# A change to a kernel

A Trainium2 kernel in raw Bass. Each change is traced through the code before it is run; then its result is given, and at the end why.

## The inputs

From the reference program:

~~~python
kernel_name = 'mk_vit_tower_cls_d1_tok_img1024_r4_720e75'
~~~

The reference program's inputs, by name, type and shape:

~~~text
x: float32 [32, 3, 96, 96]
cls_tok: float32 [1, 1, 256]
L0_tok_W: float32 [256, 768]
L0_tok_b: float32 [256]
L0_tok_pos_embd: float32 [1, 36, 256]
L0_attn_Wq: float32 [256, 256]
L0_attn_Wk: float32 [256, 256]
L0_attn_Wv: float32 [256, 256]
L0_attn_Wo: float32 [256, 256]
L0_attn_Wg1: float32 [256, 16]
L0_attn_Wg2: float32 [16, 256]
L0_attn_ln_w: float32 [256]
L0_attn_ln_b: float32 [256]
L0_ffn_gate_weight: float32 [32, 256]
L0_ffn_gate_bias: float32 [32]
L0_ffn_w_gate: float32 [32, 256, 128]
L0_ffn_w_up: float32 [32, 256, 128]
L0_ffn_w_down: float32 [32, 128, 256]
L0_ffn_shared_w_gate: float32 [256, 128]
L0_ffn_shared_w_up: float32 [256, 128]
L0_ffn_shared_w_down: float32 [128, 256]
L0_ffn_anchor_w_gate: float32 [16, 256, 64]
L0_ffn_anchor_w_up: float32 [16, 256, 64]
L0_ffn_anchor_w_down: float32 [16, 64, 256]
~~~

## The kernel

This version passes the check below. Parts that the changes do not touch are left out, as marked.

~~~python
from contextlib import ExitStack
import numpy as np
import concourse.bass as bass
from concourse import mybir
F32 = mybir.dt.float32
I32 = mybir.dt.int32
U32 = mybir.dt.uint32
ALU = mybir.AluOpType
ACT = mybir.ActivationFunctionType
AX = mybir.AxisListType
P = 128
D = 256
KC = D // P
IMAGES, PATCHES = 32, 36
SEQ = PATCHES + 1
TOKENS = IMAGES * SEQ
PC = 3 * 16 * 16 // P
HEADS, HD = 16, 16
TT = 3 * SEQ
TP = 112
TILES = [TT] * (IMAGES // 3) + [IMAGES % 3 * SEQ]
NT = len(TILES)
BLOCKS = [[0, 1], [2, 3], [4, 5], [6, 7], [8, 9], [10]]
# ... lines 24 to 26 left out
FIRST = [tiles[0] * TT for tiles in BLOCKS]
# ... lines 28 to 30 left out
EXPERTS, GROUPS, TOPK = 32, 4, 6
GE = EXPERTS // GROUPS
ANCHORS = 16
LISTS = EXPERTS + ANCHORS
CHOICES = TOPK + 1
RANKED = EXPERTS + 2
TAKEN = 2.0 ** 100
ROUTED_SCALE, ANCHOR_ALPHA = 0.2, 0.1
HIDDEN, ANCHOR_HIDDEN = P, P // 2
UP_COLS, ANCHOR_UP_COLS = KC * 2 * HIDDEN, KC * 2 * ANCHOR_HIDDEN
WX, ANCHOR_WX = UP_COLS + D, ANCHOR_UP_COLS + D
ANCHOR_COLS = ANCHORS * ANCHOR_WX
# ... lines 43 to 58 stand in the diff
def build(nc, pt, wt, posr, brow, wqkv, wo, wg1, wg2, lnwb, gwt, gbias, sgu, sd, wx,
          ident_c, cmask_c, turn_c, parity_c, cs_c, before_c, small_c, out):
    with ExitStack() as ctx:
        def sb(name, shape, dt=F32):
            return ctx.enter_context(nc.sbuf_tensor(name, shape, dt))
        def sem(name):
            return ctx.enter_context(nc.semaphore(name))
        W = sb("W", [P, W_COLS])
# ... lines 67 to 105 left out
        bias_rt = sb("bias_rt", [P, EXPERTS])
        w_sgu = sb("w_sgu", [P, KC, D])
        w_sd = sb("w_sd", [P, D])
        ident = sb("ident", [P, P])
        causal = sb("causal", [TT, TT])
        turn = sb("turn", [P, P])
        parity = sb("parity", [P, 2])
# ... lines 113 to 125 stand in the diff
        e_sb = sb("e_sb", [P, 2 * HEADS * TT])
        energy = e_sb[:, :].rearrange("p (u h t) -> p u h t", u=2, h=HEADS)
        stats = sb("stats", [P, 2, 6])
        mv = sb("mv", [P, 3, 2, 2])
        nwt = sb("nwt", [P, 4, 3, 2])
        nwt_i = nwt[:, :, :, :].bitcast(I32)
        sig = sb("sig", [P, 2, EXPERTS])
# ... lines 133 to 143 left out
        base = sb("base", [P, LISTS])
        warm = sb("warm", [P, 1])
        least = sb("least", [P, 2 * GROUPS])
        fifth = sb("fifth", [P, 2])
        magic = sb("magic", [P, 3, 2])
        rnk = sb("rnk", [P, 2, LISTS])
# ... lines 150 to 164 stand in the diff
            at[0] += n
            assert at[0] <= 2 * HEADS * TT
            return v
        G = later(4 * ROW).rearrange("p (u r) -> p u r", u=4)
        GT = later(2 * D).rearrange("p (u k s) -> p u k s", u=2, k=KC)
        S = later(2 * P).rearrange("p (u s) -> p u s", u=2)
# ... lines 171 to 184 stand in the diff
        emb_ps, h_emb, ln_ok, xn_ok, xnT_ps, xnT_ok = (sem("emb_ps"), sem("h_emb"), sem("ln_ok"), sem("xn_ok"),
                                                        sem("xnT_ps"), sem("xnT_ok"))
        qk_ps, qk_ok, v_ps, v_ok, wg_ps, wg_ok = (sem("qk_ps"), sem("qk_ok"), sem("v_ps"), sem("v_ok"), sem("wg_ps"),
                                                  sem("wg_ok"))
        gate_ps, gate_ok, rot_ps, rope_ok, qh_ok = sem("gate_ps"), sem("gate_ok"), sem("rot_ps"), sem("rope_ok"), sem("qh_ok")
        en_ps, en_ok, av_ps, og_ok, sq_ok = sem("en_ps"), sem("en_ok"), sem("av_ps"), sem("og_ok"), sem("sq_ok")
        wo_ps, h2_ok, x2_ok, x2T_ps, x2T_ok = (sem("wo_ps"), sem("h2_ok"), sem("x2_ok"), sem("x2T_ps"), sem("x2T_ok"))
        rt_ps, rt_ok, ch_ok, ch_done, rank_ps, slot_ok = (sem("rt_ps"), sem("rt_ok"), sem("ch_ok"), sem("ch_done"),
                                                          sem("rank_ps"), sem("slot_ok"))
        su_ps, ss_ok, sh_ok, sd_ps, hs_ok = sem("su_ps"), sem("ss_ok"), sem("sh_ok"), sem("sd_ps"), sem("hs_ok")
        wide_ok, fold_ps, bias_ok, fold_ok = sem("wide_ok"), sem("fold_ps"), sem("bias_ok"), sem("fold_ok")
        dchain = sem("dchain")
        ini, ini_d = sem("ini"), sem("ini_d")
        scat, scat_anchor, empty = sem("scat"), sem("scat_anchor"), sem("empty")
        cols_ok, table_ps, table_ok = sem("cols_ok"), sem("table_ps"), sem("table_ok")
        g_ld = [sem(f"g_ld{u}") for u in range(4)]
# ... lines 201 to 227 stand in the diff
        def patch_view(b):
            lo = PC * FIRST[b]
            return patches[:, lo:lo + PC * SIZES[b]].rearrange("p (c t) -> p c t", c=PC)
        def load_chunk(eng, c):
            n = SIZES[0]
            eng.dma_start(w_patch[:, c, :], wt[:, c, :]).then_inc(chunk[c], 16)
            eng.dma_start(patches[:, c * n:(c + 1) * n], pt[:, c * n:(c + 1) * n]).then_inc(chunk[c], 16)
# ... lines 235 to 243 left out
        def _(sp):
            for c in range(0, PC, 2):
                load_chunk(sp, c)
            for dst, src in ((posb, posr), (brow_sb, brow)):
                sp.dma_start(dst[:, :], src).then_inc(ld["first"], 16)
            for dst, src in ((w_g1, wg1), (w_g2, wg2)):
                sp.dma_start(dst[:, :], src).then_inc(ld["gates"], 16)
            for dst, src in ((ident, ident_c), (small, small_c)):
                sp.dma_start(dst[:, :], src).then_inc(ld["consts"], 16)
            def load_patches(b):
                lo = PC * FIRST[b]
                sp.dma_start(patches[:, lo:lo + PC * SIZES[b]], pt[:, lo:lo + PC * SIZES[b]]).then_inc(ld[f"patch{b}"], 16)
            load_patches(1)
            sp.dma_start(w_qkv[:, :, :], wqkv).then_inc(ld["consts"], 16)
            for dst, src in ((turn, turn_c), (parity, parity_c)):
                sp.dma_start(dst[:, :], src).then_inc(ld["consts"], 16)
            sp.dma_start(cossin[:, :, :], cs_c).then_inc(ld["consts"], 16)
            for dst, src in ((w_o, wo), (ln_wb, lnwb), (w_route, gwt), (w_sgu, sgu)):
                sp.dma_start(dst[:, :, :], src).then_inc(ld["rest"], 16)
            for dst, src in ((causal, cmask_c), (before, before_c), (bias_rt, gbias), (w_sd, sd)):
                sp.dma_start(dst[:, :], src).then_inc(ld["rest"], 16)
            for b in range(2, NB):
                load_patches(b)
# ... lines 267 to 276 stand in the diff
            sp.wait_ge(h2_ok, NT)
            for p in range(LATE_PIECES):
                width = -(-(late[2] - late[1]) // LATE_PIECES)
                lo = late[1] + p * width
                hi = min(lo + width, late[2])
                sp.dma_start(W[:, lo:hi], wx[:, lo:hi]).then_inc(ld["late1"], 16)
# ... lines 283 to 290 stand in the diff
                    sp.wait_ge(meta_ok, i - 3)
                else:
                    sp.wait_ge(av_ps, NT)
                row = entry(mybir.EngineType.SP, 1, i, DUMMY_ROW)
# ... lines 295 to 305 stand in the diff
                sp.dma_start(out_v[:, lo:hi, :], h[0:TP, lo:hi, :]).then_inc(out_st, 16)
            sp.wait_ge(out_st, 16 * len(PIECES[-1]))
# ... lines 308 to 321 stand in the diff
                    pool.indirect_dma_start(rows_d, bass.IndirectOffsetOnAxis(ap=slot[0:n, t, j:j + 1], axis=0),
                                            xrow[0:n, t, :], None).then_inc(done, 16)
            half = CHOICES // 2 + 1
            for b, tiles in enumerate(BLOCKS[:-1]):
                pool.wait_ge(slot_ok, b + 1)
                for t in tiles:
                    scatter(t, [0], scat_anchor)
                for t in tiles:
                    scatter(t, range(1, half if t == NT - 2 else CHOICES), scat)
            pool.wait_ge(slot_ok, NB)
# ... lines 332 to 344 stand in the diff
                t, at = BLOCKS[b][i], i * TT
                if b and lo == 0:
                    pe.wait_ge(ld[f"patch{b}"], 16)
                if i == 0 and b and lo == 0:
# ... lines 349 to 358 left out
            def fold():
                pe.wait_ge(ld["rest"], 16 * 8)
                pe.wait_ge(ini, 5)
# ... lines 362 to 368 left out
            def normed_transposes(b):
# ... lines 370 to 372 left out
                for t in BLOCKS[b]:
                    i, at = within(b, t)
# ... lines 375 to 378 left out
            def project_heads(b):
                n = SIZES[b]
                pe.wait_ge(xnT_ok, b + 1)
                for half in range(2):
                    for c in range(KC):
                        lo = half * D + c * P
# ... lines 385 to 388 left out
            def project_values(b):
                for t in BLOCKS[b]:
                    i, at = within(b, t)
# ... lines 392 to 495 left out
            def shared_up(b):
# ... lines 497 to 501 left out
                elif b < 4:
                    pe.wait_ge(en_ok, 4 * NT)
# ... lines 504 to 510 left out
            def shared_down(b):
# ... lines 512 to 516 left out
                for t in BLOCKS[b]:
                    (i, at), n = within(b, t), TILES[t]
                    m = pe.matmul(down_bank(b)[0:n, i * D:(i + 1) * D], s_hid[:, b % 2, at:at + n], w_sd[:, :],
                                  start=True, stop=True)
# ... lines 521 to 529 stand in the diff
                if j == -1:
                    embed(0, 0)
                    embed(0, 1)
                    gate_weights()
# ... lines 534 to 604 left out
            pe.wait_ge(table_ok, 1)
            pe.wait_ge(hs_ok, NB)
            def turn_rows(i, u):
                pe.wait_ge(g_ld[u % 4], (i - u % 4) * 4 + 16)
# ... lines 609 to 643 stand in the diff
                load_chunk(act, c)
            def widen():
                act.wait_ge(ld["rest"], 16 * 8)
                act.wait_ge(ini, 5)
                for k in range(KC):
                    act.activation(w_ow[:, k, :], w_o[:, k, :], ACT.Copy, scale=ln_wb[:, k, 0:1])
# ... lines 650 to 652 left out
            def fold_bias():
                act.wait_ge(fold_ps, 1)
                act.copy(bias_o[:, :], B[3][:, 0:D]).then_inc(bias_ok, 1)
            def normal(dst, src, t, b, w, done):
                n, i = TILES[t], t - BLOCKS[b][0]
                act.activation(dst, src, ACT.Identity, scale=nwt[0:n, 1, w, i:i + 1], bias=nwt[0:n, 3, w, i:i + 1]).then_inc(done, 1)
# ... lines 659 to 664 left out
            def normed_copy(b):
                act.wait_ge(xnT_ps, b + 1)
                act.copy(xnT[:, :, 0:SIZES[b]], two_chunks(B[1], SIZES[b])).then_inc(xnT_ok, 1)
            def qkv_copies(b):
# ... lines 669 to 673 left out
                for t in BLOCKS[b]:
# ... lines 675 to 677 left out
                    act.copy(v_pad[0:n, i, :, 2 * HD:3 * HD], of_pair[:, :, 1, :]).then_inc(v_ok, 1)
            def gate_tanh(b):
                act.wait_ge(gate_ps, b + 1)
                act.activation(gate_th[:, :, 0:SIZES[b]], two_chunks(B[2], SIZES[b]), ACT.Tanh, scale=0.5).then_inc(gate_ok, 1)
            def split_heads(b):
                act.wait_ge(rope_ok, b + 1)
                for odd in range(2):
                    m = act.activation(q_two[:, odd, :, 0:SIZES[b]], qk[:, 0:KC, 0:SIZES[b]], ACT.Copy,
                                       scale=parity[:, odd:odd + 1])
# ... lines 687 to 694 left out
            def second_copy(b):
                act.wait_ge(x2T_ps, b + 1)
                act.copy(x2T[:, :, FIRST[b]:FIRST[b] + SIZES[b]], two_chunks(B[1], SIZES[b])).then_inc(x2T_ok, 1)
# ... lines 698 to 708 left out
            act.wait_ge(ini, 1)
            act.activation(warm[:, :], ones[:, 0:1], ACT.Silu)
            act.wait_ge(wg_ps, 1)
            act.copy(w_gate[:, :, :].rearrange("p k d -> p (k d)"), B[2][:, 0:KC * D]).then_inc(wg_ok, 1)
            for j in range(0, NB + 1):
                _, ahead, mid, last = stage(j)
# ... lines 715 to 745 left out
            def list_weights(i, anchor):
                size = ANCHOR_WX if anchor else WX
                top = (ANCHOR_COLS if anchor else W_COLS) - size
                return W[:, bass.ds(entry(mybir.EngineType.Activation, 0, i, top), size)]
# ... lines 750 to 782 stand in the diff
            def mark(ins):
                count[0] += 1
                ins.then_inc(dchain, 1)
                return count[0]
            def until(n):
                dve.wait_ge(dchain, n)
            def step(ins):
                until(mark(ins))
# ... lines 791 to 817 left out
            def norms(ahead):
                if ahead is not None:
                    dve.wait_ge(xn_ok, BLOCKS[ahead][-1] + 1)
# ... lines 821 to 823 left out
                dve.scalar_tensor_tensor(nwt[:, 3, 1:3, :], mv[:, 1:3, :, 0], -1.0, nwt[:, 1, 1:3, :],
                                         ALU.mult, ALU.mult).then_inc(ln_ok, 1)
            def choose_eight(b):
# ... lines 827 to 831 left out
                ahead, tie = cmp[0:n, 0, 0:k], cmp[0:n, 1, 0:k]
                dve.wait_ge(rt_ok, b + 1)
                step(dve.tensor_tensor(sct, s, bias_rt[0:n, :].unsqueeze(1).to_broadcast([n, k, EXPERTS]), ALU.add))
                for g in range(GROUPS * k):
                    lo = g % GROUPS * GE
# ... lines 837 to 859 left out
            def take_experts(b):
                k, n = len(BLOCKS[b]), TT
                dve.scalar_tensor_tensor(chosen[0:n, 0:k, 0:EXPERTS], swept[0:n, 0:k, 0:EXPERTS], TAKEN,
                                         ones[0:n, 0:k * EXPERTS].rearrange("p (k e) -> p k e", k=k), ALU.is_equal, ALU.mult)
                return mark(dve.tensor_tensor(ai[0:n, 0:k], ti[0:n, 0:k, 2], unit[0:n, 0:k], ALU.logical_shift_right))
            def anchor_number(b):
                k, n = len(BLOCKS[b]), TT
                return mark(dve.tensor_copy(group_of[0:n, 0:k], ai[0:n, 0:k]))
# ... lines 868 to 874 stand in the diff
                dve.wait_ge(ch_ok, b + 1)
                return mark(dve.tensor_tensor(xrow[0:n, t0:t0 + k, D:D + EXPERTS], chosen[0:n, 0:k, 0:EXPERTS],
                                              sig[0:n, 0:k, :], ALU.mult))
            def weight_sums(b):
                t0, k, n = BLOCKS[b][0], len(BLOCKS[b]), TT
                return mark(dve.reduce_sum(wsum[0:n, 0, 0:k], xrow[0:n, t0:t0 + k, D:D + EXPERTS], axis=AX.X))
# ... lines 881 to 886 left out
            def weights(b):
                t0, k, n = BLOCKS[b][0], len(BLOCKS[b]), TT
                w = xrow[0:n, t0:t0 + k, D:D + EXPERTS]
                dve.tensor_tensor(w, w, wsum[0:n, 1, 0:k].unsqueeze(2).to_broadcast([n, k, EXPERTS]),
                                  ALU.mult).then_inc(ch_done, 1)
# ... lines 892 to 946 left out
            def place(b):
# ... lines 948 to 957 left out
                dve.scalar_tensor_tensor(slot[0:TT, t0:t0 + k, :], top_slots[0:TT, 0:k, :], -1.0,
                                         ones[0:TT, 0:8 * k].rearrange("p (k e) -> p k e", k=k),
                                         ALU.add, ALU.mult).then_inc(slot_ok, 1)
                dve.wait_ge(slot_ok, b + 1)
            def embedded(b):
                dve.wait_ge(emb_ps, b + 1)
                t0, k, n = BLOCKS[b][0], len(BLOCKS[b]), TILES[BLOCKS[b][0]]
                dve.tensor_tensor(h[0:n, t0:t0 + k, :], B[0][0:n, 0:k * D].rearrange("p (k d) -> p k d", k=k),
                                  posb[0:n, :].unsqueeze(1).to_broadcast([n, k, D]), ALU.add).then_inc(h_emb, 1)
# ... lines 967 to 975 left out
            def rope(b):
# ... lines 977 to 988 left out
                dve.tensor_tensor(qk[:, :, 0:n], qk[:, :, 0:n], rp[:, :, 0:n], ALU.add).then_inc(rope_ok, 1)
                dve.wait_ge(rope_ok, b + 1)
            def mask_energy(b, t):
                i, n = t - BLOCKS[b][0], TILES[t]
                for r in range(STRIPS):
                    dve.wait_ge(en_ps, 4 * t + r + 1)
                    dve.tensor_tensor(energy[0:n, i, 4 * r:4 * r + 4, 0:n],
                                      B[4 + r][0:n, 0:4 * n].rearrange("p (h t) -> p h t", h=4),
                                      causal[0:n, 0:n].unsqueeze(1).to_broadcast([n, 4, n]),
                                      ALU.mult).then_inc(en_ok, 1)
            def apply_gate(b):
# ... lines 1000 to 1002 left out
                dve.scalar_tensor_tensor(og[:, :, 0:n], gate_th[:, :, 0:n], 1.0,
                                         B[2][:, 0:KC * BT].rearrange("p (c t) -> p c t", c=KC)[:, :, 0:n],
                                         ALU.add, ALU.mult).then_inc(og_ok, 1)
# ... lines 1006 to 1018 left out
            def add_attention(b):
                for t in BLOCKS[b]:
                    i, n = t - BLOCKS[b][0], TILES[t]
                    dve.scalar_tensor_tensor(h[0:n, t, :], B[3 + 4 * i][0:n, 0:D], nwt[0:n, 1, 0, i:i + 1], h[0:n, t, :],
                                             ALU.mult, ALU.add).then_inc(h2_ok, 1)
# ... lines 1024 to 1031 left out
            def shared_mult(b):
# ... lines 1033 to 1036 left out
                dve.tensor_tensor(s_hid[:, b % 2, 0:n], s_gate[:, b % 2, 0:n], up_bank(b)[:, BT:BT + n],
                                  ALU.mult).then_inc(sh_ok, 1)
            def shared_add(b):
# ... lines 1040 to 1042 left out
                dve.tensor_tensor(rows, down_bank(b)[0:n, 0:k * D].rearrange("p (k d) -> p k d", k=k), rows, ALU.add).then_inc(hs_ok, 1)
# ... lines 1044 to 1060 left out
            dve.wait_ge(ini, 5)
            step(dve.tensor_tensor(posb[:, :], posb[:, :], brow_sb[:, :], ALU.add))
            for j in range(-1, NB + 1):
                coming, ahead, mid, last = stage(j)
# ... lines 1065 to 1100 left out
                if 0 < j < NB:
                    norms(ahead)
                if ahead is not None and j > 0:
                    add_bias(ahead)
            shared_mult(2)
# ... lines 1106 to 1174 stand in the diff
                    m = dve.tensor_tensor(h[0:TP, lo:hi, :], h[0:TP, lo:hi, :], sums[:, c, lo:hi, :], ALU.add)
                    if c == CH - 1:
                        m.then_inc(fin_ok, 1)
                if c < CH - 1:
                    step(m)
def host_layout(a):
# ... lines 1181 to 1190 left out
    def lists(gate, up, down):
        n, _, hidden = gate.shape
# ... lines 1193 to 1208 left out
def constants():
    tok = np.arange(TT)
    img, pos = tok // SEQ, tok % SEQ
    causal = ((img[:, None] == img[None]) & (pos[None] >= pos[:, None])).astype(np.float32)
    inv = (1.0 / np.float32(10000.0) ** (np.arange(0, HD, 2, dtype=np.float32) / np.float32(HD))).astype(np.float32)
    ang = np.arange(SEQ).astype(np.float32)[:, None] * inv[None]
    cos, sin = np.cos(ang).T, np.sin(ang).T
    cs = np.stack([np.concatenate([cos, cos], 0), np.concatenate([-sin, sin], 0)], 1)
    cs = np.tile(cs, (P // HD, 1, 1))
    row = np.arange(P)
# ... lines 1219 to 1231 stand in the diff
    import concourse.bacc as bacc
    from concourse.bass_utils import run_bass_kernel_spmd
    nc = bacc.Bacc("TRN2", target_bir_lowering=False, num_devices=1)
    arrays, args = {}, {}
    for name, a in {**host_layout(inputs), **constants()}.items():
# ... lines 1237 to 1243 stand in the diff
    return rows[:TOKENS].reshape(IMAGES, SEQ, D)
~~~

## The check

Each version is built for the chip and then run in the instruction-level simulator with its race detector on. The run must end, and the outputs must be finite and agree with the reference within bounds. A version can fail by a data race, a semaphore race, a deadlock, NaN or inf, wrong values, a read of memory that it has not written, or a refusal by the build. The simulator fills memory that was never written with NaN and refuses most reads of bytes that still belong to an earlier tile. The race detector takes semaphore waits and drains, with what follows from them, as order. Queue order serves between TensorE's matmuls and transposes, except in the row-tile case below; on another engine it does not order a compute instruction's write after an earlier compute instruction's read, whatever the distance. It also counts as data races, when nothing orders them, two engines on one PSUM bank and 32-partition quadrant, reads included; two matmuls from different row tiles of one tiling mode into one bank and quadrant; and two Pool instructions in which different Q7 cores both read or both write the same 16 partitions, the cores being counted from each operand's start partition. A wait on an engine's compute instruction covers its earlier compute instructions. Most reads of SBUF or PSUM bytes last written under another tensor's name are refused, padding included.

## Change 1, to the kernel above

~~~diff
--- before.py
+++ after.py
@@ -43,16 +43,37 @@
 W_COLS = EXPERTS * WX + ANCHOR_COLS
 LIST_ROWS = TOKENS
 DUMMY_ROW = LISTS * LIST_ROWS
-ROW = D + LISTS + 1
+ALPHA_COL, TOKEN_COL = D + EXPERTS, D + EXPERTS + 1
+ROW = TOKEN_COL + 1
 ROUTED_TILES = (TOKENS * TOPK + EXPERTS * (P - 1)) // P
-ANCHOR_TILES = (TOKENS + ANCHORS * (P - 1)) // P
+ANCHOR_PACKED = -(-TOKENS // P)
+ANCHOR_TILES = ANCHOR_PACKED + ANCHORS - 1
 XT = ROUTED_TILES + ANCHOR_TILES
 CH = 4
-FILL_ROW = NT * TP
-SUM_ROWS = 11 * P
+RING = D + 1
+SUM_ROWS = NT * TP
+SPARE_ROW = SUM_ROWS + 16
+SUMS = SPARE_ROW + 2 * 96
+LEAD, BODY, TURNS = 12, 12, 8
+FIRST_ROUTED = 9
+def is_anchor(i):
+    return 0 <= i < FIRST_ROUTED or (LEAD <= i < LEAD + BODY * TURNS and (i - LEAD) % BODY in (2, 8))
+def anchors_before(i):
+    return sum(is_anchor(k) for k in range(i))
+def routed_before(i):
+    return i - anchors_before(i)
+def adds_before(i):
+    return sum(not is_anchor(k) for k in range(i % CH, i, CH))
+def in_turn(fn, u, j):
+    return fn(u) if j is None else j * (fn(u + BODY) - fn(u)) + (2 * fn(u) - fn(u + BODY))
 EARLY_COLS = 19482
+TRI4 = 3 * LISTS
+SMALL = TRI4 + 20
 PIECES = [[(0, NT)], [(0, NT)], [(0, 6), (6, NT)], [(0, 4), (4, 7), (7, 9), (9, 10), (10, NT)]]
-assert FILL_ROW + P <= SUM_ROWS
+LAST_CHAINS = [1, 2, 3, 0]
+assert SUMS % 96 == 0 and SUMS >= SPARE_ROW + P
+assert sum(is_anchor(i) for i in range(XT)) == ANCHOR_TILES
+assert not any(is_anchor(i) for i in range(FIRST_ROUTED, LEAD + 2)) and is_anchor(FIRST_ROUTED - 1)
 LATE_PIECES = 10
 BIG = 3.0e38
 assert CH == 4 == len(PIECES) and XT % CH == 0
@@ -113,13 +134,15 @@
         cossin = sb("cossin", [P, 2, SEQ])
         before = sb("before", [P, P])
         ones = sb("ones", [P, P])
-        small = sb("small", [P, 3 * LISTS + 16 + 2])
-        iota_l, base0, tri4, pcol = (small[:, 0:LISTS], small[:, LISTS:2 * LISTS],
-                                     small[:, 2 * LISTS:2 * LISTS + 16], small[:, 2 * LISTS + 16:2 * LISTS + 17])
-        w_start = small[:, 2 * LISTS + 17:3 * LISTS + 17]
+        small = sb("small", [P, SMALL])
+        of_lists = small[:, 0:3 * LISTS].rearrange("p (q l) -> p q l", q=3)
+        iota_a, base0, tri4 = small[:, LISTS:LISTS + ANCHORS], small[:, 2 * LISTS:3 * LISTS], small[:, TRI4:TRI4 + 16]
+        pcol, number, of_anchor, spare_row = (small[:, TRI4 + 16 + q:TRI4 + 17 + q] for q in range(4))
+        ring = sb("ring", [P, ANCHOR_PACKED * RING])
         h = sb("h", [P, NT, D])
         xrow = sb("xrow", [P, NT, ROW])
-        xrow_i = xrow[:, :, :].bitcast(I32)
+        token_row = sb("token_row", [P, NT + 1], I32)
+        spare = sb("spare", [P, 2, ANCHOR_PACKED])
         x2T = sb("x2T", [P, KC, TOKENS])
         s_gate = sb("s_gate", [P, 2, BT])
         s_hid = sb("s_hid", [P, 2, BT])
@@ -150,15 +173,12 @@
         claimed = sb("claimed", [P, 2, LISTS])
         top_slots = sb("top_slots", [P, 2, 8])
         slot = sb("slot", [P, NT, 8], I32)
-        dups = sb("dups", [P, P])
         wsum = sb("wsum", [P, 2, 2])
-        cnt_i = sb("cnt_i", [P, LISTS], I32)
-        tabf = sb("tabf", [P, 6, LISTS])
-        tcol = sb("tcol", [P, 8])
-        table = sb("table", [1, 3, P], I32)
-        fresh = sb("fresh", [P, P])
+        cnt_i = sb("cnt_i", [P, 2, LISTS], I32)
+        tcol = sb("tcol", [P, 16])
+        table = sb("table", [1, 4, P], I32)
+        valid = turn
         padrow = sb("padrow", [P, ROW])
-        padrow_i = padrow[:, :].bitcast(I32)
         at = [0]
         def later(n):
             v = e_sb[:, at[0]:at[0] + n]
@@ -171,14 +191,16 @@
         H = later(2 * P).rearrange("p (u s) -> p u s", u=2)
         UPW = sb("UPW", [P, 2, UP_COLS])
         Y = later(4 * D).rearrange("p (u s) -> p u s", u=4)
-        G_i = G.bitcast(I32)
+        tabf = e_sb[:, 0:18 * LISTS].rearrange("p (q l) -> p q l", q=18)
+        edges = later(2 * P).rearrange("p (u s) -> p u s", u=2)
         wcol = sb("wcol", [P, XT])
         tok_of = sb("tok_of", [P, XT], I32)
         tok = sb("tok", [P, CH], I32)
+        tok_anchor = sb("tok_anchor", [P, ANCHOR_PACKED], I32)
         sums = W[0:TP, 0:CH * NT * D].rearrange("p (c t d) -> p c t d", c=CH, t=NT)
         B = [ctx.enter_context(nc.psum_tensor(f"B{i}", [P, 512], F32)) for i in range(8)]
         rows_d = nc.dram_tensor("rows_d", [DUMMY_ROW + P, ROW], F32).ap()
-        sums_d = [nc.dram_tensor(f"sums{c}_d", [SUM_ROWS, D], F32).ap() for c in range(CH)]
+        sums_d = [nc.dram_tensor(f"sums{c}_d", [SUMS, D], F32).ap() for c in range(CH)]
         ld = {n: sem(f"ld_{n}") for n in ["first", "gates", "consts", "rest", "lists", "late0", "late1"] +
               [f"patch{b}" for b in range(1, NB)]}
         chunk = [sem(f"chunk{c}") for c in range(PC)]
@@ -201,27 +223,18 @@
         T_ps, gt_ok, U_ps, silu_ok, H_ok, upw_ok, D_ps, Y_ok = (
             sem("T_ps"), sem("gt_ok"), sem("U_ps"), sem("silu_ok"), sem("H_ok"), sem("upw_ok"), sem("D_ps"), sem("Y_ok"))
         added = [sem(f"added{c}") for c in range(CH)]
-        meta_ok = sem("meta_ok")
+        meta_ok, acc_ok, tok_ok, ring_ok, ids_ok = sem("meta_ok"), sem("acc_ok"), sem("tok_ok"), sem("ring_ok"), sem("ids_ok")
         fin_ld = [[sem(f"fin_ld{c}_{q}") for q in range(len(PIECES[c]))] for c in range(CH)]
         fin_ok, out_st = sem("fin_ok"), sem("out_st")
         block = ctx.enter_context(nc.Block())
-        def is_anchor(i, anchor):
-            return i < ANCHOR_TILES if isinstance(i, int) else anchor
         def groups(eng, body):
-            def straight(lo, hi):
-                for i in range(lo, hi):
-                    body(i, i, i < ANCHOR_TILES)
-            def loop(lo, hi, anchor):
-                with eng.Fori(lo // 4, hi // 4) as j:
-                    for u in range(4):
-                        body(4 * j + u, u + 4, anchor)
-            last_anchor = (ANCHOR_TILES - 2) // 4 * 4
-            first_routed = -(-(ANCHOR_TILES + 1) // 4) * 4
-            straight(0, 4)
-            loop(4, last_anchor, True)
-            straight(last_anchor, first_routed)
-            loop(first_routed, XT - 4, False)
-            straight(XT - 4, XT)
+            for i in range(LEAD):
+                body(i, i, None)
+            with eng.Fori(1, TURNS + 1) as j:
+                for q in range(BODY):
+                    body(BODY * j + q, LEAD + q, j)
+            for i in range(LEAD + BODY * TURNS, XT):
+                body(i, i, None)
         def entry(engine, q, i, top):
             return nc.values_load(table[0:1, q, bass.ds(i, 1)], engines=(engine,), min_val=0, max_val=top,
                                   skip_runtime_bounds_check_because="the table is computed within these bounds")
@@ -267,10 +280,13 @@
             sp.wait_ge(ini, 5)
             sp.dma_start(rows_d[0:DUMMY_ROW, :].rearrange("(l r) n -> r l n", r=LIST_ROWS)[0:P, :, :],
                          padrow[:, :].unsqueeze(1).to_broadcast([P, LISTS, ROW])).then_inc(empty, 16)
+            lo = EXPERTS * LIST_ROWS - P
+            sp.dma_start(rows_d[lo:lo + ANCHORS * LIST_ROWS, :].rearrange("(l r) n -> r l n", r=LIST_ROWS)[0:P, :, :],
+                         padrow[:, :].unsqueeze(1).to_broadcast([P, ANCHORS, ROW])).then_inc(empty, 16)
             sp.dma_start(W[:, 0:late[0]], wx[:, 0:late[0]]).then_inc(ld["lists"], 16)
             for c in range(CH):
-                sp.dma_start(sums_d[c].rearrange("(a p) n -> p a n", p=P),
-                             padrow[:, 0:D].unsqueeze(1).to_broadcast([P, SUM_ROWS // P, D])).then_inc(ini_d, 16)
+                sp.dma_start(sums_d[c].rearrange("(p a) n -> p a n", p=96),
+                             padrow[0:96, 0:D].unsqueeze(1).to_broadcast([96, SUMS // 96, D])).then_inc(ini_d, 16)
             sp.dma_start(rows_d[DUMMY_ROW:DUMMY_ROW + P, :], padrow[:, :]).then_inc(ini_d, 16)
             sp.wait_ge(h_emb, NB)
             sp.dma_start(W[:, late[0]:late[1]], wx[:, late[0]:late[1]]).then_inc(ld["late0"], 16)
@@ -283,8 +299,8 @@
             sp.wait_ge(scat_anchor, 16 * NT)
             sp.wait_ge(ini_d, 16 * (CH + 1))
             sp.wait_ge(table_ok, 1)
-            def load_rows(i, u, anchor):
-                if isinstance(i, int) and i == ANCHOR_TILES:
+            def load_rows(i, u, j):
+                if isinstance(i, int) and i == FIRST_ROUTED:
                     sp.wait_ge(scat, 16 * NT * TOPK)
                 if not isinstance(i, int) or i >= 4:
                     sp.wait_ge(T_ps, i - 3)
@@ -295,11 +311,11 @@
                 sp.dma_start(G[:, u % 4, :], rows_d[bass.ds(row, P), :]).then_inc(g_ld[u % 4], 16)
             groups(sp, load_rows)
             sp.wait_ge(D_ps, XT)
-            for c in range(CH):
-                sp.wait_ge(added[c], 16 * (XT // CH))
-                by_partition = sums_d[c][0:FILL_ROW, :].rearrange("(p t) n -> p t n", t=NT)
-                for q, (lo, hi) in enumerate(PIECES[c]):
-                    sp.dma_start(sums[:, c, lo:hi, :], by_partition[:, lo:hi, :]).then_inc(fin_ld[c][q], 16)
+            for k, c in enumerate(LAST_CHAINS):
+                sp.wait_ge(added[c], 16 * (adds_before(XT + c) + (ANCHOR_PACKED if k == CH - 1 else 0)))
+                by_partition = sums_d[c][1:SUM_ROWS + 1, :].rearrange("(p t) n -> p t n", t=NT)
+                for q, (lo, hi) in enumerate(PIECES[k]):
+                    sp.dma_start(sums[:, k, lo:hi, :], by_partition[:, lo:hi, :]).then_inc(fin_ld[k][q], 16)
             out_v = out.rearrange("(p t) n -> p t n", t=NT)
             for q, (lo, hi) in enumerate(PIECES[-1]):
                 sp.wait_ge(fin_ok, q + 1)
@@ -308,14 +324,18 @@
         @block.gpsimd
         def _(pool):
             pool.memset(ones[:, :], 1.0).then_inc(ini, 1)
-            pool.memset(padrow[:, 0:ROW - 1], 0.0)
-            pool.iota(padrow_i[:, ROW - 1:ROW], pattern=[[0, 1]], base=FILL_ROW, channel_multiplier=1).then_inc(ini, 1)
-            pool.memset(xrow[:, :, D + EXPERTS:D + LISTS], ANCHOR_ALPHA)
-            pool.iota(xrow_i[:, :, ROW - 1], pattern=[[1, NT]], base=0, channel_multiplier=NT).then_inc(ini, 1)
+            pool.memset(padrow[:, 0:TOKEN_COL], 0.0)
+            pool.memset(xrow[:, :, ALPHA_COL:TOKEN_COL], ANCHOR_ALPHA)
+            pool.iota(token_row[:, 0:NT], pattern=[[1, NT]], base=1, channel_multiplier=NT)
+            pool.iota(token_row[:, NT:NT + 1], pattern=[[0, 1]], base=SPARE_ROW, channel_multiplier=1).then_inc(ids_ok, 1)
+            pool.wait_ge(ids_ok, 1)
+            pool.tensor_copy(padrow[:, TOKEN_COL:ROW], token_row[:, NT:NT + 1]).then_inc(ini, 1)
+            pool.tensor_copy(xrow[:, :, TOKEN_COL], token_row[:, 0:NT]).then_inc(ini, 1)
             pool.memset(h[:, :, :], 0.0).then_inc(ini, 1)
             pool.memset(v_pad[:, :, :, :], 0.0).then_inc(ini, 1)
+            pool.memset(ring[:, :], 0.0).then_inc(ring_ok, 1)
             pool.wait_ge(ini, 5)
-            pool.wait_ge(empty, 16)
+            pool.wait_ge(empty, 32)
             def scatter(t, choices, done):
                 n = TILES[t]
                 for j in choices:
@@ -332,13 +352,22 @@
             scatter(NT - 1, [0], scat_anchor)
             for t in (NT - 2, NT - 1):
                 scatter(t, range(half if t == NT - 2 else 1, CHOICES), scat)
-            def add_rows(i, u, anchor):
+            def add_rows(i, u, j):
+                if is_anchor(u):
+                    return
                 c = u % CH
-                pool.wait_ge(Y_ok, i + 1)
+                pool.wait_ge(Y_ok, in_turn(routed_before, u, j) + 1)
                 pool.nop(nofuse=True)
                 pool.indirect_dma_start(sums_d[c], bass.IndirectOffsetOnAxis(ap=tok[:, c:c + 1], axis=0),
                                         Y[:, c, :], None, compute_op=ALU.add).then_inc(added[c], 16)
             groups(pool, add_rows)
+            c = LAST_CHAINS[-1]
+            pool.wait_ge(acc_ok, ANCHOR_TILES)
+            pool.wait_ge(tok_ok, 1)
+            pool.wait_ge(added[c], 16 * adds_before(XT + c))
+            for t in range(ANCHOR_PACKED):
+                pool.indirect_dma_start(sums_d[c], bass.IndirectOffsetOnAxis(ap=tok_anchor[:, t:t + 1], axis=0),
+                                        ring[:, t * RING:t * RING + D], None, compute_op=ALU.add).then_inc(added[c], 16)
         @block.tensor
         def _(pe):
             def embed(b, i, lo=0, hi=PC):
@@ -521,9 +550,10 @@
                 m.then_inc(sd_ps, 1)
             def table_rows():
                 pe.wait_ge(cols_ok, 1)
-                for q in range(3):
-                    pe.matmul(B[6][0:1, q * P:(q + 1) * P], tcol[:, q:q + 1], ident[:, :], start=True, stop=True)
-                pe.matmul(B[6][:, 3 * P:4 * P], ones[:, :], dups[:, :], start=True, stop=True).then_inc(table_ps, 1)
+                for q, column in enumerate((0, 8, 1, 9)):
+                    pe.matmul(B[6][0:1, q * P:(q + 1) * P], tcol[:, column:column + 1], ident[:, :], start=True, stop=True)
+                pe.matmul(B[1][:, 0:2 * P], ones[:, :], edges[:, :, :].rearrange("p a b -> p (a b)"),
+                          start=True, stop=True).then_inc(table_ps, 1)
             for j in range(-1, NB + 1):
                 coming, ahead, mid, last = stage(j)
                 tiles = BLOCKS[mid] if mid is not None else []
@@ -609,35 +639,37 @@
                 for k in range(KC):
                     m = pe.transpose(B[u % 2][:, k * P:(k + 1) * P], G[:, u % 4, k * P:(k + 1) * P], ident[:, :])
                 m.then_inc(T_ps, 1)
-            def up(i, u, anchor):
+            def up(i, u):
                 pe.wait_ge(gt_ok, i + 1)
                 pe.wait_ge(upw_ok, i + 1)
-                parts = 1 if anchor else 2
+                parts = 1 if is_anchor(u) else 2
                 for m in range(parts):
                     for k in range(KC):
                         at = (k * parts + m) * P
                         mm = pe.matmul(B[2 + u % 2][:, m * P:(m + 1) * P], UPW[:, u % 2, at:at + P], GT[:, u % 2, k, :],
                                        start=k == 0, stop=k == KC - 1)
                 mm.then_inc(U_ps, 1)
-            def down(i, u, anchor):
+            def down(i, u):
+                anchor = is_anchor(u)
                 size, at = (ANCHOR_WX, ANCHOR_UP_COLS) if anchor else (WX, UP_COLS)
                 e = entry(mybir.EngineType.PE, 0, i, (ANCHOR_COLS if anchor else W_COLS) - size)
-                if isinstance(i, int) and i == ANCHOR_TILES:
+                if isinstance(i, int) and i == FIRST_ROUTED:
                     pe.wait_ge(ld["late0"], 16)
                     pe.wait_ge(ld["late1"], 16 * LATE_PIECES)
                 pe.wait_ge(H_ok, i + 1)
-                pe.matmul(B[6 + u % 2][:, 0:D], H[:, u % 2, :], W[:, bass.ds(e, size)][:, at:at + D],
+                n = ANCHOR_HIDDEN if anchor else HIDDEN
+                pe.matmul(B[6 + u % 2][:, 0:D], H[0:n, u % 2, :], W[0:n, bass.ds(e, size)][:, at:at + D],
                           start=True, stop=True).then_inc(D_ps, 1)
-            def list_tile(i, u, anchor):
-                up(i, u, anchor)
+            def list_tile(i, u, j):
+                up(i, u)
                 if not isinstance(i, int) or i + 2 < XT:
                     turn_rows(i + 2, u + 2)
                 if not isinstance(i, int) or i >= 1:
-                    down(i - 1, u - 1, is_anchor(i - 1, anchor))
+                    down(i - 1, u - 1)
             turn_rows(0, 0)
             turn_rows(1, 1)
             groups(pe, list_tile)
-            down(XT - 1, XT - 1, False)
+            down(XT - 1, XT - 1)
         @block.scalar
         def _(act):
             for c in range(1, PC, 2):
@@ -750,33 +782,34 @@
             def copy_up(weights, u, anchor):
                 n = ANCHOR_UP_COLS if anchor else UP_COLS
                 act.copy(UPW[:, u % 2, 0:n], weights[:, 0:n]).then_inc(upw_ok, 1)
-            def hidden_silu(i, u, anchor):
-                n = ANCHOR_HIDDEN if anchor else HIDDEN
-                ahead = not isinstance(i, int) or i + 2 < XT
-                if isinstance(i, int) and i + 2 == ANCHOR_TILES:
+            def hidden_silu(i, u, j):
+                n = ANCHOR_HIDDEN if is_anchor(u) else HIDDEN
+                ahead = j is not None or i + 2 < XT
+                if j is None and i + 2 == FIRST_ROUTED:
                     act.wait_ge(ld["late0"], 16)
                     act.wait_ge(ld["late1"], 16 * LATE_PIECES)
                 if ahead:
-                    weights = list_weights(i + 2, is_anchor(i + 2, anchor))
+                    weights = list_weights(i + 2, is_anchor(u + 2))
                 act.wait_ge(U_ps, i + 1)
                 act.activation(S[0:n, u % 2, :], B[2 + u % 2][0:n, 0:P], ACT.Silu).then_inc(silu_ok, 1)
                 if ahead:
-                    copy_up(weights, u + 2, is_anchor(i + 2, anchor))
-                if not isinstance(i, int) or i >= 1:
-                    weigh(i - 1, u - 1)
-            def weigh(i, u):
+                    copy_up(weights, u + 2, is_anchor(u + 2))
+                if u > 0 and not is_anchor(u - 1):
+                    weigh(i - 1, u - 1, j)
+            def weigh(i, u, j):
+                c = u % CH
                 act.wait_ge(D_ps, i + 1)
                 act.wait_ge(meta_ok, i + 1)
-                if not isinstance(i, int) or i >= CH:
-                    act.wait_ge(added[u % 4], (i - u % 4) * (16 // CH))
-                act.copy(tok[:, u % 4:u % 4 + 1], tok_of[:, bass.ds(i, 1)])
-                act.activation(Y[:, u % 4, :], B[6 + u % 2][:, 0:D], ACT.Copy, scale=wcol[:, bass.ds(i, 1)]).then_inc(Y_ok, 1)
+                if adds_before(u) > 0:
+                    act.wait_ge(added[c], 16 * in_turn(adds_before, u, j))
+                act.copy(tok[:, c:c + 1], tok_of[:, bass.ds(i, 1)])
+                act.activation(Y[:, c, :], B[6 + u % 2][:, 0:D], ACT.Copy, scale=wcol[:, bass.ds(i, 1)]).then_inc(Y_ok, 1)
             act.wait_ge(ld["lists"], 16)
             act.wait_ge(table_ok, 1)
             copy_up(list_weights(0, True), 0, True)
             copy_up(list_weights(1, True), 1, True)
             groups(act, hidden_silu)
-            weigh(XT - 1, XT - 1)
+            weigh(XT - 1, XT - 1, None)
         @block.vector
         def _(dve):
             count = [0]
@@ -868,7 +901,7 @@
             def take_anchors(b):
                 k, n = len(BLOCKS[b]), TT
                 dve.tensor_tensor(chosen[0:n, 0:k, EXPERTS:LISTS], group_of[0:n, 0:k].unsqueeze(2).to_broadcast([n, k, ANCHORS]),
-                                  iota_l[0:n, 0:ANCHORS].unsqueeze(1).to_broadcast([n, k, ANCHORS]),
+                                  iota_a[0:n, :].unsqueeze(1).to_broadcast([n, k, ANCHORS]),
                                   ALU.is_equal).then_inc(ch_ok, 1)
             def raw_weights(b):
                 t0, k, n = BLOCKS[b][0], len(BLOCKS[b]), TT
@@ -1106,69 +1139,119 @@
             choose(NB - 1)
             shared_add(2)
             place(NB - 1)
-            counts, tiles_of, ends, starts, mine, t5 = (tabf[:, q, :] for q in range(6))
-            list_c, row_c, weight_c, start_c, over_c, base_c, used_c, dup_c = (tcol[:, q:q + 1] for q in range(8))
+            E = EXPERTS
+            lead, row_start, counts, behind = (tabf[:, q, :] for q in range(4))
+            row_end, starts, ends, mine, t5, many, new = (tabf[:, q, :] for q in range(4, 11))
+            picked = tabf[:, 11:18, :]
+            list_c, weight_c, base_c, lead_c, start_c, count_c, behind_c, used_c, row_c, place_c, lo_c, hi_c, t_c, shift_c, \
+                from_c, to_c = (tcol[:, q:q + 1] for q in range(16))
             step(dve.scalar_tensor_tensor(counts, base[:, :], -1.0, base0, ALU.add, ALU.subtract))
-            step(dve.tensor_scalar(cnt_i[:, :], counts, float(P - 1), None, ALU.add))
-            step(dve.tensor_scalar(cnt_i[:, :], cnt_i[:, :], 7, None, ALU.logical_shift_right))
-            step(dve.tensor_copy(tiles_of, cnt_i[:, :]))
-            dve.tensor_tensor_scan(ends[:, 0:EXPERTS], ones[:, 0:EXPERTS], tiles_of[:, 0:EXPERTS],
-                                   float(ANCHOR_TILES), ALU.mult, ALU.add)
-            step(dve.tensor_tensor_scan(ends[:, EXPERTS:LISTS], ones[:, 0:ANCHORS], tiles_of[:, EXPERTS:LISTS],
-                                        0.0, ALU.mult, ALU.add))
-            step(dve.tensor_tensor(starts, ends, tiles_of, ALU.subtract))
+            step(dve.tensor_scalar(cnt_i[:, 0, :], counts, float(P - 1), None, ALU.add))
+            step(dve.tensor_scalar(cnt_i[:, 0, :], cnt_i[:, 0, :], 7, 7, ALU.logical_shift_right, ALU.logical_shift_left))
+            dve.tensor_copy(mine[:, 0:E], cnt_i[:, 0, 0:E])
+            step(dve.tensor_copy(mine[:, E:LISTS], counts[:, E:LISTS]))
+            dve.tensor_tensor_scan(row_end[:, 0:E], ones[:, 0:E], mine[:, 0:E], 0.0, ALU.mult, ALU.add)
+            step(dve.tensor_tensor_scan(row_end[:, E:LISTS], ones[:, E:LISTS], mine[:, E:LISTS], 0.0, ALU.mult, ALU.add))
+            dve.tensor_scalar(cnt_i[:, 0, :], row_end, float(P - 1), None, ALU.add)
+            step(dve.tensor_tensor(row_start, row_end, mine, ALU.subtract))
+            step(dve.tensor_copy(cnt_i[:, 1, :], row_start))
+            step(dve.tensor_scalar(cnt_i[:, :, :], cnt_i[:, :, :], 7, None, ALU.logical_shift_right))
+            dve.memset(new[:, 0:1], 0.0)
+            dve.tensor_copy(ends, cnt_i[:, 0, :])
+            step(dve.tensor_copy(lead, cnt_i[:, 1, :]))
+            dve.tensor_tensor(new[:, 1:LISTS], lead[:, 1:LISTS], lead[:, 0:LISTS - 1], ALU.is_equal)
+            dve.scalar_tensor_tensor(behind, lead, -float(P), row_start, ALU.mult, ALU.add)
+            step(dve.tensor_tensor(t5, ends, lead, ALU.subtract))
+            step(dve.scalar_tensor_tensor(many, counts, 0.0, t5, ALU.is_gt, ALU.mult))
+            dve.tensor_tensor_scan(ends[:, 0:E], ones[:, 0:E], many[:, 0:E], float(ANCHOR_TILES), ALU.mult, ALU.add)
+            dve.tensor_tensor_scan(ends[:, E:LISTS], ones[:, E:LISTS], many[:, E:LISTS], 0.0, ALU.mult, ALU.add)
+            step(dve.scalar_tensor_tensor(t5, new, -1.0, behind, ALU.add, ALU.mult))
+            step(dve.tensor_tensor(starts, ends, many, ALU.subtract))
+            dve.tensor_tensor_scan(behind[:, 0:E], new[:, 0:E], t5[:, 0:E], 0.0, ALU.mult, ALU.add)
+            step(dve.tensor_tensor_scan(behind[:, E:LISTS], new[:, E:LISTS], t5[:, E:LISTS], 0.0, ALU.mult, ALU.add))
             shared_mult(3)
-            dve.tensor_scalar(mine, starts, pcol, None, ALU.is_le)
-            step(dve.tensor_scalar(t5, ends, pcol, None, ALU.is_gt))
-            step(dve.tensor_tensor(mine, mine, t5, ALU.mult))
-            step(dve.tensor_scalar(counts, counts, -float(P), 0.0, ALU.add, ALU.max))
+            dve.tensor_tensor(lead, lead, starts, ALU.subtract)
+            step(dve.tensor_scalar(t5, ends, number, None, ALU.is_gt))
+            step(dve.scalar_tensor_tensor(mine, starts, number, t5, ALU.is_le, ALU.mult))
             dve.reduce_sum(used_c, mine, axis=AX.X)
-            for col, of_list in ((start_c, starts), (over_c, counts), (base_c, base0), (weight_c, iota_l), (list_c, w_start)):
-                step(dve.tensor_tensor(t5, mine, of_list, ALU.mult))
-                step(dve.reduce_sum(col, t5, axis=AX.X))
-            step(dve.tensor_tensor(dup_c, pcol, start_c, ALU.subtract))
-            step(dve.tensor_scalar(dup_c, dup_c, float(P), None, ALU.mult))
-            step(dve.tensor_tensor(row_c, dup_c, over_c, ALU.min))
-            step(dve.tensor_tensor(dup_c, dup_c, row_c, ALU.subtract))
-            step(dve.tensor_tensor(row_c, row_c, base_c, ALU.add))
-            step(dve.tensor_scalar(used_c, used_c, -float(DUMMY_ROW), float(DUMMY_ROW), ALU.mult, ALU.add))
-            dve.tensor_tensor(row_c, row_c, used_c, ALU.add)
-            dve.tensor_scalar(dups[:, :], ident[:, :], dup_c, None, ALU.mult)
+            dve.tensor_tensor(picked[:, 0:3, :], of_lists, mine.unsqueeze(1).to_broadcast([P, 3, LISTS]), ALU.mult)
+            step(dve.tensor_tensor(picked[:, 3:7, :], tabf[:, 0:4, :], mine.unsqueeze(1).to_broadcast([P, 4, LISTS]), ALU.mult))
+            step(dve.reduce_sum(tcol[:, 0:7], picked, axis=AX.X))
+            step(dve.scalar_tensor_tensor(t_c, lead_c, number, used_c, ALU.add, ALU.mult))
+            dve.scalar_tensor_tensor(place_c, t_c, float(RING), of_anchor, ALU.mult, ALU.mult)
+            step(dve.scalar_tensor_tensor(lo_c, t_c, -float(P), start_c, ALU.mult, ALU.add))
+            dve.tensor_scalar(from_c, lo_c, 0.0, None, ALU.is_lt)
+            step(dve.tensor_scalar(hi_c, lo_c, count_c, float(P), ALU.add, ALU.min))
+            step(dve.scalar_tensor_tensor(t_c, hi_c, -1.0, behind_c, ALU.mult, ALU.subtract))
+            step(dve.scalar_tensor_tensor(t_c, t_c, float(P), from_c, ALU.add, ALU.mult))
+            dve.tensor_scalar(used_c, used_c, -float(DUMMY_ROW), float(DUMMY_ROW), ALU.mult, ALU.add)
+            step(dve.tensor_tensor(shift_c, t_c, behind_c, ALU.add))
+            dve.scalar_tensor_tensor(from_c, lo_c, 0.0, shift_c, ALU.max, ALU.add)
+            dve.tensor_tensor(base_c, base_c, used_c, ALU.add)
+            dve.tensor_tensor(t_c, lo_c, shift_c, ALU.add)
+            step(dve.tensor_tensor(to_c, hi_c, shift_c, ALU.add))
+            dve.tensor_scalar(edges[:, 0, :], ident[:, :], from_c, None, ALU.mult)
+            dve.tensor_scalar(edges[:, 1, :], ident[:, :], to_c, None, ALU.mult)
+            dve.tensor_tensor(row_c, base_c, t_c, ALU.subtract)
             dve.tensor_scalar(weight_c, weight_c, float(D), None, ALU.add).then_inc(cols_ok, 1)
             shared_mult(4)
             shared_add(3)
             dve.wait_ge(table_ps, 1)
-            dve.tensor_copy(table[:, :, :].rearrange("p a b -> p (a b)"), B[6][0:1, 0:3 * P])
-            dve.tensor_scalar(fresh[:, :], B[6][:, 3 * P:4 * P], pcol, None, ALU.is_le).then_inc(table_ok, 1)
+            dve.tensor_copy(table[:, :, :].rearrange("p a b -> p (a b)"), B[6][0:1, 0:4 * P]).then_inc(table_ok, 1)
+            step(dve.tensor_scalar(edges[:, :, :].rearrange("p a b -> p (a b)"), B[1][:, 0:2 * P], pcol, None, ALU.is_gt))
+            step(dve.tensor_tensor(valid[:, :], edges[:, 1, :], edges[:, 0, :], ALU.subtract))
             dve.wait_ge(table_ok, 1)
             shared_mult(5)
             shared_add(4)
             shared_add(5)
+            def place_of(i):
+                return entry(mybir.EngineType.DVE, 3, i, (ANCHOR_PACKED - 1) * RING)
             def take_rows(i, v):
-                dyn = not isinstance(i, int)
+                at = entry(mybir.EngineType.DVE, 2, i, ALPHA_COL)
+                mask = valid[:, bass.ds(i, 1)]
+                if is_anchor(v):
+                    token = ring[:, bass.ds(place_of(i) + D, 1)]
                 dve.wait_ge(T_ps, i + 1)
-                if dyn or i >= 2:
+                if not isinstance(i, int) or i >= 2:
                     dve.wait_ge(U_ps, i - 1)
                 dve.tensor_copy(GT[:, v % 2, :, :].rearrange("p k s -> p (k s)"), B[v % 2][:, 0:D]).then_inc(gt_ok, 1)
-                at = entry(mybir.EngineType.DVE, 2, i, ROW - 1)
-                dve.tensor_tensor(wcol[:, bass.ds(i, 1)], G[:, v % 4, bass.ds(at, 1)], fresh[:, bass.ds(i, 1)], ALU.mult)
-                dve.tensor_copy(tok_of[:, bass.ds(i, 1)], G_i[:, v % 4, ROW - 1:ROW]).then_inc(meta_ok, 1)
-            def hidden(i, u, anchor):
+                dve.tensor_tensor(wcol[:, bass.ds(i, 1)], G[:, v % 4, bass.ds(at, 1)], mask, ALU.mult)
+                if is_anchor(v):
+                    if not isinstance(i, int) or i >= 1:
+                        dve.wait_ge(meta_ok, i)
+                    dve.scalar_tensor_tensor(token, G[:, v % 4, TOKEN_COL:ROW], mask, token, ALU.mult, ALU.add).then_inc(meta_ok, 1)
+                else:
+                    dve.tensor_copy(tok_of[:, bass.ds(i, 1)], G[:, v % 4, TOKEN_COL:ROW]).then_inc(meta_ok, 1)
+            def accumulate(i, v, j):
+                total = ring[:, bass.ds(place_of(i), D)]
+                dve.wait_ge(D_ps, i + 1)
+                dve.wait_ge(meta_ok, i + 1)
+                if anchors_before(v) > 0:
+                    dve.wait_ge(acc_ok, in_turn(anchors_before, v, j))
+                dve.scalar_tensor_tensor(total, B[6 + v % 2][:, 0:D], wcol[:, bass.ds(i, 1)], total,
+                                         ALU.mult, ALU.add).then_inc(acc_ok, 1)
+            def hidden(i, u, j):
                 dve.wait_ge(silu_ok, i + 1)
-                if anchor:
-                    if isinstance(i, int) and i < 2:
-                        dve.memset(H[ANCHOR_HIDDEN:P, u % 2, :], 0.0)
+                if is_anchor(u):
                     n = ANCHOR_HIDDEN
                     ups = B[2 + u % 2][n:2 * n, 0:P]
                 else:
                     n = HIDDEN
                     ups = B[2 + u % 2][:, P:2 * P]
                 dve.tensor_tensor(H[0:n, u % 2, :], S[0:n, u % 2, :], ups, ALU.mult).then_inc(H_ok, 1)
-                if not isinstance(i, int) or i + 2 < XT:
+                if is_anchor(u - 1):
+                    accumulate(i - 1, u - 1, j)
+                if j is not None or i + 2 < XT:
                     take_rows(i + 2, u + 2)
+            dve.wait_ge(ring_ok, 1)
             take_rows(0, 0)
             take_rows(1, 1)
             groups(dve, hidden)
+            dve.wait_ge(meta_ok, XT)
+            tokens = ring[:, :].rearrange("p (t r) -> p t r", r=RING)[:, :, D]
+            step(dve.tensor_scalar(spare[:, 0, :], tokens, 0.0, spare_row, ALU.is_equal, ALU.mult))
+            step(dve.tensor_tensor(spare[:, 1, :], spare[:, 0, :], tokens, ALU.add))
+            dve.tensor_copy(tok_anchor[:, :], spare[:, 1, :]).then_inc(tok_ok, 1)
             for c in range(CH):
                 for q, (lo, hi) in enumerate(PIECES[c]):
                     dve.wait_ge(fin_ld[c][q], 16)
@@ -1219,13 +1302,15 @@
     turn = (row[:, None] == (row[None] ^ (HD // 2))).astype(np.float32)
     parity = (row[:, None] // HD % 2 == np.arange(2)[None]).astype(np.float32)
     before = np.triu(np.ones((P, P), np.float32), 1)
-    small = np.zeros((P, 3 * LISTS + 16 + 2), np.float32)
-    small[:, 0:LISTS] = np.arange(LISTS)
-    small[:, LISTS:2 * LISTS] = np.arange(LISTS) * LIST_ROWS
-    small[:, 2 * LISTS:2 * LISTS + 16] = np.tril(np.ones((GROUPS, GROUPS)), -1).ravel()
-    small[:, 2 * LISTS + 16] = np.arange(P)
-    small[:, 2 * LISTS + 17:3 * LISTS + 17] = [ANCHOR_COLS + e * WX if e < EXPERTS else (e - EXPERTS) * ANCHOR_WX
-                                               for e in range(LISTS)]
+    small = np.zeros((P, SMALL), np.float32)
+    small[:, 0:LISTS] = [ANCHOR_COLS + e * WX if e < EXPERTS else (e - EXPERTS) * ANCHOR_WX for e in range(LISTS)]
+    small[:, LISTS:2 * LISTS] = np.minimum(np.arange(LISTS), EXPERTS)
+    small[:, 2 * LISTS:3 * LISTS] = np.arange(LISTS) * LIST_ROWS
+    small[:, TRI4:TRI4 + 16] = np.tril(np.ones((GROUPS, GROUPS)), -1).ravel()
+    small[:, TRI4 + 16] = row
+    small[:, TRI4 + 17] = [anchors_before(i) if is_anchor(i) else ANCHOR_TILES + routed_before(i) for i in row]
+    small[:, TRI4 + 18] = [is_anchor(i) for i in row]
+    small[:, TRI4 + 19] = SPARE_ROW + row
     return dict(ident_c=np.eye(P, dtype=np.float32), cmask_c=causal, turn_c=turn, parity_c=parity, cs_c=cs.astype(np.float32),
                 before_c=before, small_c=small)
 def kernel(**inputs):
@@ -1237,7 +1322,7 @@
         a = np.ascontiguousarray(a)
         arrays[f"in_{name}"] = a
         args[name] = nc.dram_tensor(f"in_{name}", a.shape, mybir.dt.from_np(a.dtype), kind="ExternalInput").ap()
-    out = nc.dram_tensor("out_h", (FILL_ROW, D), F32, kind="ExternalOutput").ap()
+    out = nc.dram_tensor("out_h", (SUM_ROWS, D), F32, kind="ExternalOutput").ap()
     build(nc, **args, out=out)
     r = run_bass_kernel_spmd(nc, [arrays], core_ids=[0])
     rows = r.results[0]["out_h"].reshape(TP, NT, D)[:TT].transpose(1, 0, 2).reshape(NT * TT, D)
~~~

### Trace

1. Hunks in order.
   - Constants: ROW 305→290, RING=257, SUMS, `is_anchor`, `anchors_before`, `adds_before`, `in_turn`, LAST_CHAINS.
   - Buffers: `small` grows; `ring`, `token_row`, `spare`, `tok_anchor` are new; `dups` and `fresh` go; `valid = turn`; `tabf` and `edges` lie in `e_sb`.
   - Semaphores: acc_ok, tok_ok, ring_ok, ids_ok.
   - `groups`: 12 straight bodies, a loop of 8 turns by 12 bodies, then 4 straight.
   - SP: a second `empty` DMA, the fill of `sums_d`, the row-load wait, final loads by LAST_CHAINS.
   - Pool: token ids, `ring` memset, routed adds only, 10 last anchor adds.
   - PE: table in B[6] and B[1]; 64-row anchor down.
   - ACT: `weigh` for routed tiles only. DVE: table arithmetic, `take_rows`, `accumulate`, `spare`. Host constants follow.

2. Counts. ROUTED_TILES = (7104+4064)//128 = 87; ANCHOR_PACKED = 10; ANCHOR_TILES = 25; XT = 112. Anchors are tiles 0..8 plus two in each of 8 turns: 9+16 = 25. The loop covers i = 12..107 and the tail 108..111. SUMS = 1248+192 = 1440 = 96·15. These asserts hold.

3. Do the two `empty` DMAs overlap? The first fills rows 0..127 of each list; the second fills the 128 rows before each anchor base. LIST_ROWS is 1184, so they are disjoint. Pool waits for 32, the full total of both. Closed.

4. Pool setup. The iotas write `token_row`, ids_ok rises on the second, and `pool.wait_ge(ids_ok, 1)` precedes both copies. The increments of `ini` remain 5: ones, padrow, xrow, h, v_pad. `ring` is zeroed before DVE's `dve.wait_ge(ring_ok, 1)`. Closed.

5. Does `tabf` under G collide with row loads? `e_sb` offsets: G 1160, GT 512, S 256, H 256, Y 1024, edges 256, a sum of 3464 of 3552. `tabf` takes columns 0..863, inside G. Its last read precedes the DVE instruction that raises table_ok, and SP waits for `table_ok` before loading. Closed.

6. B[1]: can PE's `turn_rows(1, 1)` overwrite it before DVE reads the edges? table_ok rises before that read, but PE also waits `hs_ok, NB`, whose last increment is in `shared_add(5)`, after both edge steps. Closed. Whether an earlier shared bank shares B[1] rests on omitted lines.

7. Table arithmetic. An anchor list starting in a packed tile is shifted left by the first start's offset; a tail is shifted right by P−hi. For starts at 0, 100 and 150 (counts 100, 50, ...): tile 0 has list 0 at 0..99 and list 1 at 100..127. Tile 1 has list 1's tail, lo = −28, hi = 22, moved to 106..127, and the next list from 150 moved from 22 to 0. No overlap. The tail's source row is base+50−128, before the base but inside the second `empty` fill. An unused tile gets lo = hi = 0, DUMMY_ROW and an empty mask. Closed.

8. Do the 10 last anchor adds meet in one row? Only the last packed tile has unused places (1280−1184 = 96), and those get distinct `SPARE_ROW + p`; real tokens occur once. They are issued after `added[c]` holds the chain's full count. Disjoint rows, so closed.

9. `in_turn`: j=1 gives fn(u), j=2 gives fn(u+12). For routed_before and anchors_before at u=11: anchors_before(11) = 9, and anchors_before(23) = 11. Correct. `take_rows` and `copy_up` reach u+2 = 24 and 25; neither is an anchor, and the same holds at i = 108 and 109. Closed.

10. `weigh` in the loop. The first body has q=0, u=12, and calls `weigh(i - 1, u - 1, j)` with u−1 = 11, since `is_anchor(11)` is false. Inside:
   `if adds_before(u) > 0:` / `act.wait_ge(added[c], 16 * in_turn(adds_before, u, j))`.
   The guard is Python, evaluated once for the emitted loop body. adds_before(11) counts non-anchors in range(3, 11, 4) = {3, 7}. Both are below FIRST_ROUTED = 9, so the count is 0 and no wait is emitted at this position for any j. Is that sound on later turns?
   - j=1: i=11, no earlier add on chain 3. Sound.
   - j=2: i=23. Chain 3 had adds for tiles 11, 15, 19, since (19−12)%12 = 7 is routed. The value in_turn would give is 2·adds(11)... = adds_before(23) = 3, so a wait for 48 is needed, and the guard has removed it.
   - j=8: i=95, the same omission.

11. Does another wait cover it? At i=19 Pool issues
   `pool.indirect_dma_start(sums_d[c], ... ap=tok[:, c:c + 1] ..., Y[:, c, :], ...).then_inc(added[c], 16)` with c=3. At i=23 ACT writes `tok[:, 3:4]` and `Y[:, 3, :]`.
   - ACT's waits after weigh 19: tile 20 is an anchor with none; tile 21 waits added[1]; tile 22 waits added[2]. None concerns added[3].
   - D_ps, meta_ok, U_ps come from PE and DVE. Neither waits for an `added` semaphore, and SP's row loads wait T_ps only, so none inherits this DMA's completion.
   - Pool waits for Y_ok and never for `added` inside `groups`. No later DMA on the same queue helps here: ACT's waits at tiles 21 and 22 ask only for the adds of tiles 17 and 18, issued before tile 19's, and the Trainium skill's "DMA: Bandwidth & Descriptors" states that completion is not FIFO per issuing engine and that only the full semaphore increment shows that a DMA's data has landed.
   So ACT's write of Y and tok at i=23 is unordered with the DMA of tile 19 reading them. The adds of 19 and 23 into `sums_d[3]` are unordered too; the same page warns that an accumulate beside another access of the same bytes loses writes.

12. Other positions. The remaining routed u in 12..22 have adds_before > 0: u=12 counts none of 0, 4, 8, so the guard fails there as well. adds_before(12) = 0, while i=24 on chain 0 follows adds of 12 and 16 (20 is an anchor). u=13 counts 9, u=15 counts 11, u=16 counts 12; these are sound. So weigh at u=12 also lacks its wait from j=2 on, on chain 0.

13. Does a semaphore race come before it? Later waits, such as 16·4 on added[3] at i=27, ask for the whole total issued so far, so the data access at i=23 is met first.

14. DVE `accumulate`: waits D_ps, meta_ok and acc_ok; the guard anchors_before(v) > 0 holds in the loop, with 9 or more. PE's reuse of B[6 + u % 2] at i+2 waits H_ok, and DVE's accumulate precedes the corresponding H write in order. Anchor banks close.

15. Weighing. The table, ring and banks hold where printed. The guard in `weigh` is decided from the first turn and drops the `added` wait at u=11 and u=12 for turns 2 to 8. Nothing else orders ACT's overwrite of Y and tok at u=11 after Pool's DMA reads. That holds on every schedule, so a data race on SBUF is the forecast.

Verdict before the run: it fails with a data race (chance of passing: 6 in 100).

### Result

The version failed with a data race.

~~~text
RaceCondition: Single-core race (core 0)
WRITE(tok) without proper synchronization with prior op READ(tok) that updates added3 to 48, but this WRITE only waited on added3 >= 32.
Prior Instruction I-831 :  PL DMACopy out=[dt.float32@sums3_d_set:[[256, 1440], [1, 256]]] in=[dt.float32@e_sb_set+2952:[[3552, 128], [1, 256]], dt.int32@tok_set+3:[[4, 128], [1, 1]], R[Pool_last_index_829]] queue=qPoolDynamic mode=Copy oob_is_err=True cce_op=AluOpType.add single_packet=False ant_dge_precooked=False  update:S[added3]+=16
Current Instruction I-2808 : ACT TensorCopy out=[dt.int32@tok_set+3:[[4, 128], [1, 1]]] in=[dt.int32@tok_of_set:R[Activation_tmp_2813][[112, 128], [1, 1]]] 
~~~

## Trying a fix

Step 10 found this fault: `tok` column 3 is rewritten for tile 23, tile 19's add raises `added3` to 48, and the 32 was waited for at tile 19. Step 12's u=12 is the same slip. The repair tried here emits the wait throughout the loop.

~~~diff
--- before.py
+++ after.py
@@ -801,5 +801,5 @@
                 act.wait_ge(D_ps, i + 1)
                 act.wait_ge(meta_ok, i + 1)
-                if adds_before(u) > 0:
+                if j is not None or adds_before(u) > 0:
                     act.wait_ge(added[c], 16 * in_turn(adds_before, u, j))
                 act.copy(tok[:, c:c + 1], tok_of[:, bass.ds(i, 1)])
~~~

In the loop `in_turn` now gives 0, 3, 6, ... adds at u=11 and 0, 2, 4, ... at u=12, so every overwrite of `tok` and `Y` waits for the chain's previous adds. The first turn waits for zero and cannot block. The straight bodies keep their guard. The remaining risk lies after the loop, which the failing run never reached: the ten anchor adds have no waits between them and rely on disjoint rows. Chance of passing: 77 in 100.

The patched version passed the check.

The pass confirms the missing wait; it was not run on a chip. The patch cures the fault: the wait is now emitted at every weighed position of the loop, and it asks for nothing on the first turn at u = 11 and u = 12, so nothing of the change is given up. The similar guard in `accumulate` needs no mending: its anchors in the loop have 9 or more before them.

## Why change 1 failed

A guard evaluated at build time settles one emitted instruction for every turn of the loop, so it must hold for the later turns too. Before the change, `not isinstance(i, int) or i >= CH` always emitted the wait inside a loop. A chip is exposed too: the Trainium skill's "DMA: Bandwidth & Descriptors" makes the full completion semaphore the sign that a DMA's data has landed.

The trace in hindsight. Steps 10 and 11 decided it, and the message and the pass of the patched version bear them out.

Step 12 has one false phrase, "The remaining routed u in 12..22 have adds_before > 0". u = 12 gives 0, as the same step goes on to say. Its second position (tile 24 on chain 0) has the same guard slip but is not in the message; the patch emits the wait at both positions, and no run tested one alone.

Step 11 has a false phrase too, "SP's row loads wait T_ps only": `load_rows` also has `sp.wait_ge(meta_ok, i - 3)`. The conclusion stands, since `meta_ok` comes from DVE, which waits for no `added` semaphore there.

Step 6 left earlier users of B[1] to omitted lines. The pass closes that for the checker only.

To carry over. When a wait in a hardware loop body is guarded by a condition evaluated at build time, evaluate it at every emitted position, including the u−1 position that the first body handles, and ask whether a 0 on the first turn is still right on every later turn.
